# A change to a kernel

A Trainium2 kernel in raw Bass. Each change is traced through the code before it is run; then its result is given, and at the end why.

## The inputs

From the reference program:

~~~python
kernel_name = 'mk_prb_d1_jaxref_r4_85c1eb'
~~~

The reference program's inputs, by name, type and shape:

~~~text
L0_attn_x: float32 [4, 512, 512]
L0_attn_w_in: float32 [512, 2320]
L0_attn_conv_w: float32 [1280, 4]
L0_attn_conv_b: float32 [1280]
L0_attn_dt_bias: float32 [16]
L0_attn_A_log: float32 [16]
L0_attn_D: float32 [16]
L0_attn_norm_w: float32 [1024]
L0_attn_w_out: float32 [1024, 512]
L0_ffn_W1: float32 [2048, 512]
L0_ffn_W2: float32 [512, 2048]
L0_ffn_W3: float32 [2048, 512]
~~~

## The kernel

This version passes the check below. Parts that the changes do not touch are left out, as marked.

~~~python
import numpy as np
import concourse.bass as bass
from concourse import mybir
from contextlib import ExitStack
FP32, FP16, BF16, I32 = mybir.dt.float32, mybir.dt.float16, mybir.dt.bfloat16, mybir.dt.int32
ALU, ACT, AX = mybir.AluOpType, mybir.ActivationFunctionType, mybir.AxisListType
P = 128
NB, L, D = 4, 512, 512
KD = D // P
E, NH, HD, NS = 1024, 16, 64, 128
QE = E // P
CONV = E + 2 * NS
MC, MZ = CONV // P, E // P
TAPS = 4
NC = L // P
HF = 2048
JF = HF // P
EPS = 1e-5
HID = 2.0 ** -24
XS = 1024.0
NT = MC + MZ + 2 * JF
PARTS, W2R = 5, 4
AHEAD = 3
FREE_BANK = 3
DT = 2 * E + 2 * NS
B_TILE, C_TILE = QE, QE + 1
CONV_ORDER = [B_TILE, C_TILE] + list(range(QE))
G0 = 4
N_FRONT = MC + MZ
G1_PIECES = ((4, 8), (8, 12), (12, 16), (16, 18))
RING = (("1", 0), ("3", 0), ("1", 1), ("3", 1), ("1", 2), ("3", 2), ("1", 3), ("3", 3))
NRING = 5
RING_AT = {key: n for n, key in enumerate(RING)}
KC = 4
RAWS = 6
RAW_LEAD = 8
FIRST = ("B G1S C C0 DT C1 Z0 SUM C2 KA0 Z1 C3 K0 KA1 Z2 WOL C4 K1 KA2 Z3 C5 K2 KA3 Z4 C6 K3 KS Z5 C7 Z6 E0 Z7 F0 F1 "
         "A0").split()
FRONT = "CZCCZCZCZCZCPCZCZCPZ"
FIRST_AT = ([("WOQ", q, q // 2 + 1) for q in range(8)] + [("WOS", 0, 6)] + [("WOH", q, q // 2 + 7) for q in range(8)] +
            [("XL", 0, 14), ("HL", 0, 28), ("W2S", 0, 29)] +
            [("F", m, 4 * (m // 2) - 2 + m % 2) for m in range(2, JF)] + [("H", j, 30 + j) for j in range(JF)])
STEP_AT = {
    "T": (3, 7, 17, 26),
    "X": (3, 11, 18, 29),
    "S": (6, 12, 20, 27),
    "R": (8, 16, 24, 35),
    "E": (None, 6, 14, 22),
    "Y": (6, 14, 22, 32),
    "N": (8, 16, 24, 34),
    "Q": (8, 16, 24, 34),
    "V": (10, 18, 26, 36),
    "W": (12, 20, 28, 38),
}
PREP_AT = {"LN": 35, "XT": 40, "DT": 41, "SUM": 48}
def first_front():
    tokens = []
    for t in FIRST:
        head = t if t in ("G1S", "KS") or not t[-1].isdigit() else t[:-1]
        i = 0 if head == t else int(t[-1])
        tokens.append(("C", B_TILE) if t == "B" else ("C", C_TILE) if t == "C" else (head, i))
    return tokens
def make_schedule(b):
    tiles = [(k, j) for j in range(JF) for k in "AU"] + [("G", j) for j in range(JF)]
# ... lines 65 to 85 left out
    for at, _, item in sorted(steps):
        seq += tiles[n:at]
        n = max(n, at)
        seq.append(item)
    return seq + tiles[n:] + [("OUT", 0)]
WEIGHTS, EVICTED = ("C", "Z", "A", "U"), ("C", "Z", "A", "U", "H")
SCHEDULES = [make_schedule(b) for b in range(NB)]
STREAMS = [[key for key in s if key[0] in WEIGHTS] for s in SCHEDULES]
POS = [{key: n for n, key in enumerate(s)} for s in STREAMS]
LAST = SCHEDULES[NB - 1]
assert all(s == STREAMS[1] for s in STREAMS[1:])
def make_evictions():
    order = [(b, key) for b, s in enumerate(SCHEDULES) for key in s if key[0] in EVICTED]
    return {k: n for n, k in enumerate(order)}
EVICTION = make_evictions()
def make_banks(b):
    users = [key for key in SCHEDULES[b] if key[0] in WEIGHTS + ("F",)]
    return {key: ((4 + n, None) if n < 2 else ((n - 2) % 3, users[n - 3] if n >= 5 else None))
            for n, key in enumerate(users)}
BANKS = [make_banks(b) for b in range(NB)]
def make_tanhs(b):
    stream, keys = STREAMS[b], []
    for n, key in enumerate(stream):
        keys += [key] * (key[0] in "ZA") + [stream[n - 1]] * (n > 0 and stream[n - 1][0] == "C")
    return keys
TANH_KEYS = [make_tanhs(b) for b in range(NB)]
TANH = [{key: n for n, key in enumerate(keys)} for keys in TANH_KEYS]
NTANH = len(TANH[0])
C_ORDER = {i: n for n, i in enumerate(CONV_ORDER)}
class Signal:
    def __init__(self, sem, per_batch, start):
        self.sem, self.per_batch, self.start = sem, per_batch, start
    def at(self, nb, i):
        assert nb * self.per_batch + self.start + i >= 0
        return nb * self.per_batch + (self.start + i + 1)
class Steps:
    def __init__(self, sem):
        self.sem, self.n = sem, 0
    def step(self, ins):
        ins.then_inc(self.sem, 1)
        self.n += 1
        return self.n
def build(nc, x, w_in, w_dt, w1, w3, w2, w_out, conv_w, conv_b, dt_bias, a_log, d_cols, norm_w, consts, out):
    w2_mid = nc.dram_tensor("w2_mid", (P, JF, D), FP32, kind="Internal").ap()
    w2_parts = nc.dram_tensor("w2_parts", (JF, P, 2 * D), FP16, kind="Internal").ap()
    w_parts = nc.dram_tensor("w_parts", (NT, P, 2 * KD * P), FP16, kind="Internal").ap()
    cs_rows = nc.dram_tensor("cs_rows", (NB, NC, NH, P), FP32, kind="Internal").ap()
    ecs_rows = nc.dram_tensor("ecs_rows", (NB, NC, NH, P), FP32, kind="Internal").ap()
    ctx = ExitStack()
    with ctx:
        def sb(name, shape, dt=FP32):
            return ctx.enter_context(nc.sbuf_tensor(name, shape, dt))
        def sem(name):
            return ctx.enter_context(nc.semaphore(name))
        con = sb("con", [P, 4 * P])
        ident, tri_le, tri_gt, ones = (con[:, i * P:(i + 1) * P] for i in range(4))
# ... lines 142 to 155 left out
        pool_mark, first = sb("pool_mark", [P, 1]), sb("first", [P, 1])
# ... lines 157 to 160 left out
        used = [0]
        def view(words, dt=FP32):
            a = arena[:, used[0]:used[0] + words]
            used[0] += words
            return a if dt == FP32 else a.bitcast(dt)
        def cut(v, n):
            return v.rearrange("p (a b) -> p a b", a=n)
        def at(start, words):
            return arena[:, start:start + words]
        hid_at = used[0]
        hid_hi, hid_lo = cut(view(JF * L // 2, FP16), JF), cut(view(JF * L // 2, FP16), JF)
        XT = cut(view(MC * L), MC)
        gz = cut(view(MZ * L), MZ)
        csbc_at = used[0]
        csbc, Eb = cut(view(NH * P), NH), cut(view(NH * P), NH)
        Xdt_at = used[0]
        Xdt, Xdec, ecsb, state, t1, XD, y = (view(E) for _ in range(7))
        Bs, Gm = view(P), view(P)
        sqr, small = view(P), view(8)
        ssum, ytot, yhalf, yscl, yinv, nv, nr, ntmp = (small[:, i:i + 1] for i in range(8))
        row = view(1)
        w2_junk = view(D // 2, BF16)
        yh = cut(view(E // 2, FP16), QE)
        yl_at = used[0]
        yl = cut(view(E // 2, FP16), QE)
        raw_at = used[0]
        raw = [cut(view(KD * P), KD) for _ in range(2)]
        parts = [view(KD * P, FP16) for _ in range(PARTS)]
        part_hi = [cut(v[:, 0:KD * P], KD) for v in parts]
        part_lo = [cut(v[:, KD * P:2 * KD * P], KD) for v in parts]
        tb = [view(L) for _ in range(2)]
        acc_at = used[0]
        acc = [view(L) for _ in range(2)]
        hs_at = used[0]
        hs = [view(L) for _ in range(2)]
        w2s_at = used[0]
        w2s = [cut(view(D, FP16), 2) for _ in range(W2R)]
        xraw_at = used[0]
        xraw = cut(view(NC * D), NC)
        racc_at = used[0]
        racc = cut(view(NC * D), NC)
        xr_at = used[0]
        xr = [view(D) for _ in range(2)]
        W4 = NC * NH
        dr, de, du, dl, dm, dtv, av, cs_s, dec, tot = (view(W4) for _ in range(10))
        csT, ecsT = view(L)[0:NH, :], view(L)[0:NH, :]
        st = cut(view(NC * 6), NC)
        mv = cut(view(NC * 2), NC)
        lv, lr, lt, lm = (view(NC) for _ in range(4))
        rstd, nmr, rp1, nmr_cur, rp1_cur = (view(NC) for _ in range(5))
        assert used[0] <= arena_words
        TILE = KD * P
        CHUNK = 4 * TILE
        staged = at(hid_at, 2 * G0 * TILE + 8 * TILE).rearrange("p (n c) -> p n c", c=TILE)
        ring = [at(csbc_at, CHUNK), at(csbc_at + CHUNK, CHUNK)] + [at(Xdt_at + k * CHUNK, CHUNK) for k in range(3)]
        spare_at = Xdt_at + 3 * CHUNK
        ones16 = at(spare_at, P // 2).bitcast(BF16)
        wdt_raw = cut(at(spare_at + P // 2, KD * NH), KD)
        assert P // 2 + KD * NH <= E
        sq_act = at(xr_at, CHUNK // 2).bitcast(BF16)
        sq_pool = at(hs_at, CHUNK // 2).bitcast(BF16)
# ... lines 222 to 227 left out
        def front_raw(p):
            return raw[p] if p < 2 else staged[:, p - 2, :].rearrange("p (k m) -> p k m", k=KD)
        def raw_tile(p):
            return front_raw(p) if p < N_FRONT else raws[(p - N_FRONT) % RAWS]
        ps = ctx.enter_context(nc.psum_tensor("ps", [P, 8 * L], FP32))
        def bank(i, n=1):
            return ps[:, i * L:(i + n) * L]
# ... lines 235 to 247 left out
        d_xraw, d_cst, d_csbc, d_ecsb, d_out = sem("d_xraw"), sem("d_cst"), sem("d_csbc"), sem("d_ecsb"), sem("d_out")
# ... lines 249 to 260 left out
        def signal(name, per_batch, start=0):
            signals.append(Signal(sem(name), per_batch, start))
            return signals[-1]
# ... lines 264 to 273 left out
        ffn_evac = signal("ffn_evac", NC, NC)
        pe_x = signal("pe_x", NC)
        pe_b = signal("pe_b", NC)
        pe_g = signal("pe_g", NC)
        pe_off = signal("pe_off", NC - 1)
        pe_state = signal("pe_state", NC - 1)
        pe_diag = signal("pe_diag", NC, 1)
        pe_tot = signal("pe_tot", NC)
        pe_mean = signal("pe_mean", NC)
        pe_wout = signal("pe_wout", NC, 1)
        gm_ok = signal("gm_ok", NC)
        xdt_ok = signal("xdt_ok", NC)
        bs_ok = signal("bs_ok", NC)
        xd_ok = signal("xd_ok", NC)
        xdec_ok = signal("xdec_ok", NC - 1)
        esub_ok = signal("esub_ok", NC, 1)
        emin_ok = signal("emin_ok", NC)
        eexp_ok = signal("eexp_ok", NC)
        m_ok = signal("m_ok", NC)
        t1_ok = signal("t1_ok", NC - 1, 1)
        t2_ok = signal("t2_ok", NC - 1)
        state0_ok = signal("state0_ok", 1)
        sdec_ok = signal("sdec_ok", NC - 2)
        state_ok = signal("state_ok", NC - 2)
        diag_read = signal("diag_read", NC, 1)
        ygate_ok = signal("ygate_ok", NC)
        sq_ok = signal("sq_ok", NC)
        sqr_ok = signal("sqr_ok", NC)
        mean_read = signal("mean_read", NC)
        yscl_ok = signal("yscl_ok", NC)
        yh_ok = signal("yh_ok", NC)
        yl_ok = signal("yl_ok", NC)
        mamba_evac = signal("mamba_evac", NC, 1)
# ... lines 307 to 318 left out
        pe_cst = signal("pe_cst", 1)
        sums_ok = signal("sums_ok", 1)
        cst_ok = signal("cst_ok", 1)
        ecst_ok = signal("ecst_ok", 1)
        dve_steps, act_steps = sem("dve_steps"), sem("act_steps")
        N_PAR = 6
        def evicted(b, key):
            return evac.at(0, EVICTION[b, key])
        def weight_tile(key):
            kind, i = key
            return w1[i] if kind == "A" else w3[i]
        def group(p):
            return IN0 if p < G0 else IN1 if p < N_FRONT else W13
        def tile_bank(b, key):
            return bank(BANKS[b][key][0])
        def out_bank(c):
            return (bank(FREE_BANK), bank(FREE_BANK)) if c < NC - 1 else (bank(5), bank(5))
        block = ctx.enter_context(nc.Block())
        def load_raw(sp, p):
            q = p - N_FRONT
            if q >= RAWS:
                sp.wait_ge(w_lo.sem, w_lo.at(0, p - RAWS))
            elif q < 2:
                sp.wait_ge(w_lo.sem, w_lo.at(0, q))
            sp.dma_start(raws[q % RAWS].rearrange("p k m -> p (k m)"), weight_tile(STREAMS[0][p])).then_inc(d_raw[q % RAWS], 16)
        def load_w2_raw(sp, k):
            sp.wait_ge(w_lo.sem, w_lo.at(0, G0 - 2 + JF // 2 + k))
            for m in (2 * k, 2 * k + 1):
                sp.dma_start(w2_raw[m], w2[m]).then_inc(d_w2r[k], 16)
        def load_h(sp, j):
            if j >= W2R:
                sp.wait_ge(h_done, j - W2R + 1)
            sp.dma_start(h_raw[j % W2R], w2_mid[:, j, :]).then_inc(d_h[j % W2R], 16)
        def store_parts(sp, p):
            sp.wait_ge(w_lo.sem, w_lo.at(0, p))
            sp.dma_start(w_parts[POS[1][STREAMS[0][p]]], parts[p % PARTS]).then_inc(d_wst[p % PARTS], 16)
        def load_parts(sp, g):
            sp.wait_ge(tile_done.sem, tile_done.at(0, g - PARTS))
            if g < NT + PARTS:
                first = POS[0][STREAMS[1][g - NT]]
                sp.wait_ge(d_wst[g % PARTS], (NT // PARTS) * 16)
                sp.wait_ge(d_wst[first % PARTS], (first // PARTS + 1) * 16)
            sp.dma_start(parts[g % PARTS], w_parts[g % NT]).then_inc(d_parts[g % PARTS], 16)
        def load_w2(sp, b, j):
            sp.wait_ge(w2_used.sem, w2_used.at(b, j - W2R))
            sp.dma_start(w2s[j % W2R], w2_parts[j].rearrange("p (a d) -> p a d", a=2)).then_inc(d_w2s[j % W2R], 16)
        def load_ring(sp, n):
            what, k = RING[n]
            if n >= NRING:
                before, kb = RING[n - NRING]
                if before == "1":
                    sp.wait_ge(k_act, kb + 1)
                else:
                    sp.wait_ge(k_pool, 4 * (kb + 1))
            src = {"1": w1, "3": w3}[what]
            sp.dma_start(ring[n % NRING].rearrange("p (n c) -> p n c", n=4),
                         src[4 * k:4 * k + 4].rearrange("n p c -> p n c")).then_inc(d_ring[n % NRING], 16)
        @block.sync
        def _(sp):
# ... lines 378 to 392 left out
            for b in range(NB):
                for kind, i in SCHEDULES[b]:
# ... lines 395 to 397 left out
                            store_parts(sp, p + 1)
                        if b == 0 and 0 <= p + 1 - (G0 - 2 + JF // 2) < JF // 2:
                            load_w2_raw(sp, p + 1 - (G0 - 2 + JF // 2))
                        if b == 0 and N_FRONT <= p + RAW_LEAD < NT:
                            load_raw(sp, p + RAW_LEAD)
                        g = b * NT + p + PARTS - 1
                        if NT <= g < NB * NT:
                            load_parts(sp, g)
                    if kind == "K":
                        for n in range(NRING + 2 * i, min(NRING + 2 * i + 2, len(RING))):
                            load_ring(sp, n)
                    elif kind == "F":
                        sp.wait_ge(f_out_ok, i + 1)
                        sp.dma_start(w2_mid[i * 8:(i + 1) * 8].rearrange("a j d -> (a j) d"), w2m[i % 2]).then_inc(d_mid[i % 2], 16)
                    elif kind == "HL":
                        sp.wait_ge(esub_ok.sem, esub_ok.at(0, NC - 1))
                        for s in range(2):
                            sp.wait_ge(d_mid[s], 16 * (JF // 2))
                        for j in range(W2R):
                            load_h(sp, j)
                    elif kind == "H":
                        if i + W2R < JF:
                            load_h(sp, i + W2R)
                        sp.wait_ge(evac.sem, evicted(0, (kind, i)))
                        sp.dma_start(w2_parts[i].rearrange("p (a d) -> p a d", a=2), w2s[i % W2R]).then_inc(d_w2st[i % W2R], 16)
                    elif kind == "WOL":
                        sp.wait_ge(pe_xt.sem, pe_xt.at(0, NC - 1))
                        sp.dma_start(wo_raw, w_out.rearrange("(q p) d -> p q d", p=P)).then_inc(d_wo, 16)
                    elif kind == "XL":
                        if b == 0:
                            sp.wait_ge(wo_l, QE)
# ... lines 429 to 442 left out
        def three(out_ap, lhs, rhs, n):
            for i in range(n):
                for s, (a, c) in enumerate(((0, 0), (0, 1), (1, 0))):
                    ins = nc.tensor.matmul(out_ap, lhs(i, a), rhs(i, c), start=(i == 0 and s == 0),
                                           stop=(i == n - 1 and s == 2))
            return ins
        def xt_bank(nb, t):
            return bank(6 + t % 2) if nb else bank(4 + t)
        def pe_transposes(pe, nb, quarters=range(NC)):
            for t in quarters:
                pe.wait_ge(xn_ok.sem, xn_ok.at(nb, t))
                if t >= 2 and nb > 0:
                    pe.wait_ge(xl_ok.sem, xl_ok.at(nb, t - 2))
                for k in range(KD):
                    ins = nc.tensor.transpose(xt_bank(nb, t)[:, k * P:(k + 1) * P], xraw[:, t, k * P:(k + 1) * P], ident)
                ins.then_inc(pe_xt.sem, 1)
        def pe_dt_proj(pe, nb):
            if nb == 0:
                pe.wait_ge(wdt_l, 1)
            pe.wait_ge(xl_ok.sem, xl_ok.at(nb, NC - 1))
            xs, ws = (xh, xl), (wdt_hi, wdt_lo)
            for t in range(NC):
                ins = three(bank(6)[:, t * NH:(t + 1) * NH], lambda k, a: xs[a][:, k, t * P:(t + 1) * P],
                            lambda k, c: ws[c][:, k, :], KD)
            ins.then_inc(pe_dt.sem, 1)
        def pe_cumsums(pe, nb):
            pe.wait_ge(dt_a.sem, dt_a.at(nb, 0))
            nc.tensor.matmul(bank(7)[:, 0:W4], tri_le, av, start=True, stop=True)
            nc.tensor.matmul(bank(7)[:, W4:2 * W4], tri_gt, av, start=True, stop=True)
            nc.tensor.matmul(bank(7)[:, 2 * W4:3 * W4], ones, av, start=True, stop=True).then_inc(pe_sums.sem, 1)
            for t in range(NC):
                ins = nc.tensor.matmul(bank(6)[0:NH, t * P:(t + 1) * P], av[:, t * NH:(t + 1) * NH], tri_le,
                                       start=True, stop=True)
            ins.then_inc(pe_cst.sem, 1)
        def pe_norm(pe, lo, hi, done):
            nc.tensor.matmul(bank(FREE_BANK)[:, 0:hi - lo], ones, row_sq[:, lo:hi], start=True, stop=True).then_inc(done, 1)
        @block.tensor
        def _(pe):
# ... lines 481 to 487 left out
            for b in range(NB):
# ... lines 489 to 502 left out
                def project(key):
                    p = POS[b][key]
                    if b == 0:
                        pe.wait_ge(w_lo.sem, w_lo.at(0, p))
                        if p == 0:
                            pe.wait_ge(xl_ok.sem, xl_ok.at(0, NC - 1))
                    else:
                        pe.wait_ge(d_parts[p % PARTS], ((b - 1) * (NT // PARTS) + p // PARTS + 1) * 16)
                    to = claim(key)
                    w = (part_hi[p % PARTS], part_lo[p % PARTS])
                    three(to, lambda k, a: w[a][:, k, :], lambda k, c: xs[c][:, k, :], KD).then_inc(tile_done.sem, 1)
                for kind, i in SCHEDULES[b]:
# ... lines 515 to 522 left out
                    elif kind == "K":
# ... lines 524 to 533 left out
                        for k in range(KD):
                            ins = nc.tensor.matmul(bank(FREE_BANK), ones16,
                                                   sq_pool.rearrange("p (n k m) -> p n k m", n=4, k=KD)[:, :, k, :],
                                                   start=False, stop=(k == KD - 1))
                        ins.then_inc(k_sums, 1)
                    elif kind == "F":
                        to = claim((kind, i))
# ... lines 541 to 559 left out
                    elif kind == "T":
# ... lines 561 to 570 left out
                        for q in range(QE):
                            ins = nc.tensor.transpose(bank(4, 2)[:, q * P:(q + 1) * P], XT[:, q, cols], ident)
                        ins.then_inc(pe_x.sem, 1)
                        nc.tensor.transpose(bank(6)[:, 0:P], XT[:, B_TILE, cols], ident).then_inc(pe_b.sem, 1)
                        nc.tensor.matmul(bank(7)[:, 0:P], XT[:, B_TILE, cols], XT[:, C_TILE, cols],
                                         start=True, stop=True).then_inc(pe_g.sem, 1)
                    elif kind == "S":
                        pe.wait_ge(bs_ok.sem, bs_ok.at(b, c))
                        pe.wait_ge(gm_ok.sem, gm_ok.at(b, c))
                        if c > 0:
# ... lines 581 to 584 left out
                            for q in range(QE):
                                ins = nc.tensor.matmul(bank(6, 2)[:, q * P:(q + 1) * P], state[:, q * P:(q + 1) * P],
                                                       XT[:, C_TILE, cols], start=True, stop=True)
                            ins.then_inc(pe_off.sem, 1)
                        if c < NC - 1:
                            pe.wait_ge(xdec_ok.sem, xdec_ok.at(b, c))
                            for h in range(2):
                                ins = nc.tensor.matmul(bank(4 + h), Bs, Xdec[:, h * L:(h + 1) * L], start=True, stop=True)
                            ins.then_inc(pe_state.sem, 1)
                    elif kind == "Y":
                        pe.wait_ge(m_ok.sem, m_ok.at(b, c))
                        if c > 0:
                            pe.wait_ge(t1_ok.sem, t1_ok.at(b, c - 1))
                        for h in range(NH):
                            r, q = HD * (h % 2), h // 2
                            ins = nc.tensor.matmul(bank(6, 2)[r:r + HD, q * P:(q + 1) * P], Xdt[:, h * HD:(h + 1) * HD],
                                                   Eb[:, h, :], start=True, stop=True)
                        ins.then_inc(pe_diag.sem, 1)
                    elif kind == "N":
                        pe.wait_ge(sq_ok.sem, sq_ok.at(b, c))
# ... lines 605 to 608 left out
                        else:
                            pe.wait_ge(mamba_evac.sem, mamba_evac.at(b, c - 1))
                        nc.tensor.matmul(out_bank(c)[0][:, 0:1], ones, ssum, start=True, stop=True).then_inc(pe_tot.sem, 1)
                    elif kind == "V":
                        pe.wait_ge(sqr_ok.sem, sqr_ok.at(b, c))
# ... lines 614 to 621 left out
                    elif kind == "G":
# ... lines 623 to 628 left out
                        for t in (0, FREE_BANK, 1, 2):
# ... lines 630 to 633 left out
                            for s, (a, d) in enumerate(((0, 0), (0, 1), (1, 0))):
                                ins = nc.tensor.matmul(bank(t), hw[a][:, i, t * P:(t + 1) * P], w2s[i % W2R][:, d, :],
                                                       start=(i == 0 and s == 0), stop=(i == JF - 1 and s == 2),
                                                       skip_group_check=True)
                        ins.then_inc(w2_used.sem, 1)
                    elif kind == "XT":
                        pe.wait_ge(diag_read.sem, diag_read.at(b, NC - 1))
# ... lines 641 to 645 left out
        def act_xn(act, nb):
            act.wait_ge(ln_ok.sem, ln_ok.at(nb, 0))
            for t in range(NC):
                nc.scalar.activation(xraw[:, t, :], xraw[:, t, :], ACT.Identity, bias=nmr[:, t:t + 1],
                                     scale=rstd[:, t:t + 1]).then_inc(xn_ok.sem, 1)
        def act_xh(act, nb):
            for t in range(NC):
                act.wait_ge(pe_xt.sem, pe_xt.at(nb, t))
                nc.scalar.activation(xh[:, :, t * P:(t + 1) * P], xt_bank(nb, t).rearrange("p (k n) -> p k n", k=KD),
                                     ACT.Copy, scale=XS).then_inc(xh_ok.sem, 1)
        def act_dt(act, steps, nb):
            act.wait_ge(dt_raw.sem, dt_raw.at(nb, 0))
            k = steps.step(nc.scalar.activation(de, dr, ACT.Abs))
            act.wait_ge(steps.sem, k)
            nc.scalar.activation(de, de, ACT.Exp, scale=-1.0).then_inc(dt_exp.sem, 1)
            act.wait_ge(dt_u.sem, dt_u.at(nb, 0))
            nc.scalar.activation(dl, du, ACT.Ln).then_inc(dt_ln.sem, 1)
        def act_sums(act, steps, nb):
            act.wait_ge(pe_sums.sem, pe_sums.at(nb, 0))
            nc.scalar.activation(cs_s, bank(7)[:, 0:W4], ACT.Copy)
            nc.scalar.activation(dec, bank(7)[:, W4:2 * W4], ACT.Exp)
            nc.scalar.activation(tot, bank(7)[:, 2 * W4:3 * W4], ACT.Exp).then_inc(sums_ok.sem, 1)
            act.wait_ge(pe_cst.sem, pe_cst.at(nb, 0))
            if nb > 0:
                act.wait_ge(d_cst, nb * 32)
            nc.scalar.activation(csT, bank(6)[0:NH, :], ACT.Copy).then_inc(cst_ok.sem, 1)
            nc.scalar.activation(ecsT, bank(6)[0:NH, :], ACT.Exp).then_inc(ecst_ok.sem, 1)
            act.wait_ge(cst_ok.sem, cst_ok.at(nb, 0))
            act.dma_start(cs_rows[nb].rearrange("c h l -> h c l"), csT.rearrange("h (c l) -> h c l", c=NC)).then_inc(d_cst, 16)
            act.wait_ge(ecst_ok.sem, ecst_ok.at(nb, 0))
            act.dma_start(ecs_rows[nb].rearrange("c h l -> h c l"), ecsT.rearrange("h (c l) -> h c l", c=NC)).then_inc(d_cst, 16)
        @block.scalar
        def _(act):
            steps = Steps(act_steps)
            act.dma_start(con[:], consts[:, 0:4 * P]).then_inc(d_con, 16)
# ... lines 681 to 683 left out
            def square(junk, w, column, done):
                nc.scalar.activation(junk, w, ACT.Square, accum_out=row_sq[:, column:column + 1]).then_inc(done, 1)
# ... lines 686 to 691 left out
            act.wait_ge(sq_g0, 2)
            square(sq_act[:, 0:KD * NH], wdt_raw.rearrange("p k h -> p (k h)"), SQ_G0 + 2, sq_g0)
            act_xh(act, 0)
            def split_hi(p):
                if p < N_FRONT:
                    act.wait_ge(scale_g0 if p < G0 else scale_g1, 1)
                else:
                    act.wait_ge(d_raw[(p - N_FRONT) % RAWS], ((p - N_FRONT) // RAWS + 1) * 16)
                    act.wait_ge(scale_13, 1)
                act.wait_ge(tile_done.sem, tile_done.at(0, p - PARTS))
                if p >= PARTS:
                    act.wait_ge(d_wst[p % PARTS], (p // PARTS) * 16)
                n = group(p)
                nc.scalar.activation(part_hi[p % PARTS], raw_tile(p), ACT.Copy, scale=scl[:, n:n + 1]).then_inc(w_hi.sem, 1)
            for p in range(AHEAD):
                split_hi(p)
            nc.scalar.activation(wdt_hi[:], wdt_raw, ACT.Copy, scale=scl[:, IN0:IN0 + 1]).then_inc(wdt_h, 1)
            act.wait_ge(d_par, 16 * N_PAR)
            nc.scalar.activation(nega[:], nega[:], ACT.Exp).then_inc(alog_e, 1)
            for k in range(2):
                act.wait_ge(d_g1[k], 16)
                act.wait_ge(sq_g0 if k == 0 else sq_g1, 3 if k == 0 else k)
                square(sq_act, staged[:, G1_PIECES[k][0] - 2:G1_PIECES[k][1] - 2, :].rearrange("p n c -> p (n c)"), SQ_G1 + k, sq_g1)
            for b in range(NB):
                def tanh_slot(key):
                    n = TANH[b][key]
                    if n < 2:
                        if b > 0:
                            act.wait_ge(evac.sem, evicted(b - 1, STREAMS[b - 1][NT - 1]))
                        return tb[n % 2]
                    kind, i = TANH_KEYS[b][n - 2]
                    if kind == "C":
                        act.wait_ge(xt_done.sem, xt_done.at(b, C_ORDER[i]))
                    else:
                        act.wait_ge(evac.sem, evicted(b, (kind, i)))
                    return tb[n % 2]
                def finish(key):
# ... lines 729 to 731 left out
                    if kind == "C":
                        n = C_ORDER[i]
                        act.wait_ge(tile_done.sem, tile_done.at(b, p))
                        act.wait_ge(xt_done.sem, xt_done.at(b, max(n - 2, -1)))
                        if b == 1 and n < 2:
                            act.wait_ge(d_mid[n], 16 * (JF // 2))
                        nc.scalar.activation(acc[n % 2], src, ACT.Identity, scale=cw[:, i, TAPS - 1:TAPS],
                                             bias=cb[:, i:i + 1]).then_inc(acc_ok.sem, 1)
                    elif kind in "ZA":
                        slot = tanh_slot(key)
                        act.wait_ge(tile_done.sem, tile_done.at(b, p))
                        nc.scalar.activation(slot, src, ACT.Tanh, scale=(f_half if kind == "Z" else f_13)[:, 0:1]).then_inc(tanh_ok.sem, 1)
                    else:
                        if i == 0:
                            act.wait_ge(w2_used.sem, w2_used.at(b, -1))
                        act.wait_ge(evac.sem, evicted(b, key))
                        nc.scalar.activation(hid_hi[:, i, :], hs[i % 2], ACT.Copy).then_inc(hid_h.sem, 1)
                    if p > 0 and STREAMS[b][p - 1][0] == "C":
                        last = STREAMS[b][p - 1]
# ... lines 751 to 753 left out
                for kind, i in SCHEDULES[b]:
# ... lines 755 to 774 left out
                    elif kind == "F":
# ... lines 776 to 782 left out
                        elif i >= 2:
                            act.wait_ge(d_mid[i % 2], 16 * (i // 2))
                        nc.scalar.activation(w2m[i % 2], tile_bank(0, (kind, i)), ACT.Copy).then_inc(f_out_ok, 1)
                    elif kind == "H":
                        act.wait_ge(h_done, i + 1)
# ... lines 788 to 790 left out
                        else:
                            act.wait_ge(w2_used.sem, w2_used.at(0, i - W2R))
                            act.wait_ge(d_w2st[i % W2R], 16 * (i // W2R))
                        nc.scalar.activation(w2s[i % W2R][:, 0, :], bank(4), ACT.Copy, scale=f_had[:, 0:1]).then_inc(had_hi, 1)
                    elif kind == "WOQ":
                        act.wait_ge(d_wo, 16)
                        if i > 0:
                            act.wait_ge(sq_wo, i)
                        nc.scalar.activation(wo_junk, wo_raw[:, i, :], ACT.Square, scale=nw[:, i:i + 1],
                                             accum_out=row_sq[:, SQ_WO + i:SQ_WO + i + 1]).then_inc(sq_wo, 1)
                    elif kind == "WOH":
                        act.wait_ge(scale_wo, 1)
                        nc.scalar.activation(wo_hi[:, i, :], wo_raw[:, i, :], ACT.Copy, scale=nws[:, i:i + 1]).then_inc(wo_h, 1)
                    elif kind == "E":
                        if b == 0 and c == 0:
                            act.wait_ge(k_pool, 4 * KC)
                            act.wait_ge(k_act, KC)
                        elif b == 1 and c == 0:
                            act.wait_ge(h_done, JF)
                        act.wait_ge(d_cst, (b + 1) * 32)
                        act.wait_ge(esub_ok.sem, esub_ok.at(b, c - 1))
                        act.dma_start(csbc.rearrange("p h l -> p (h l)"),
                                      cs_rows[b, c].rearrange("h l -> (h l)").partition_broadcast(P)).then_inc(d_csbc, 16)
                        if c > 0:
                            act.wait_ge(t1_ok.sem, t1_ok.at(b, c - 2))
                            for r in range(2):
                                act.dma_start(ecsb[HD * r:HD * r + HD, :].rearrange("p (q l) -> p q l", q=QE),
                                              ecs_rows[b, c].rearrange("(q r) l -> r q l", r=2)[r].partition_broadcast(HD)).then_inc(d_ecsb, 16)
                    elif kind == "T":
                        if b == 0 and c == 0:
                            act.wait_ge(k_sums, KC)
                        act.wait_ge(mamba_evac.sem, mamba_evac.at(b, max(c - 2, -1)))
                        act.dma_start(xr[c % 2], x[b, c * P:(c + 1) * P, :]).then_inc(d_xr[c % 2], 16)
                        act.wait_ge(pe_b.sem, pe_b.at(b, c))
                        nc.scalar.activation(Bs, bank(6)[:, 0:P], ACT.Copy).then_inc(bs_ok.sem, 1)
                        act.wait_ge(diag_read.sem, diag_read.at(b, c - 1))
                        for q in range(QE):
                            ins = nc.scalar.activation(XD[:, q * P:(q + 1) * P], XT[:, q, c * P:(c + 1) * P], ACT.Copy,
                                                       scale=dcol[:, q:q + 1])
                        ins.then_inc(xd_ok.sem, 1)
                    elif kind == "X":
                        act.wait_ge(emin_ok.sem, emin_ok.at(b, c))
                        nc.scalar.activation(Eb, Eb, ACT.Exp).then_inc(eexp_ok.sem, 1)
                    elif kind == "S":
                        if c == 0:
                            act.wait_ge(pe_state.sem, pe_state.at(b, 0))
                            nc.scalar.activation(state, bank(4, 2), ACT.Copy).then_inc(state0_ok.sem, 1)
                    elif kind == "Y":
                        act.wait_ge(ygate_ok.sem, ygate_ok.at(b, c))
                        nc.scalar.activation(t1, y, ACT.Square, accum_out=ssum).then_inc(sq_ok.sem, 1)
                    elif kind == "N":
                        act.wait_ge(yscl_ok.sem, yscl_ok.at(b, c))
                        act.wait_ge(pe_wout.sem, pe_wout.at(b, c - 1))
                        nc.scalar.activation(yh, y.rearrange("p (q l) -> p q l", q=QE), ACT.Copy, scale=yscl).then_inc(yh_ok.sem, 1)
                    elif kind == "LN":
                        act_xn(act, i)
                    elif kind == "XT":
                        act_xh(act, i)
# ... lines 849 to 883 left out
        def dve_xl(dve, nb, quarters=range(NC)):
            for t in quarters:
                dve.wait_ge(xh_ok.sem, xh_ok.at(nb, t))
                nc.vector.scalar_tensor_tensor(out=xl[:, :, t * P:(t + 1) * P], in0=xt_bank(nb, t).rearrange("p (k n) -> p k n", k=KD),
                                               scalar=XS, in1=xh[:, :, t * P:(t + 1) * P], op0=ALU.mult,
                                               op1=ALU.subtract).then_inc(xl_ok.sem, 1)
        def heads(v):
            return v.rearrange("p (c h) -> p c h", c=NC)
        def dve_dt(dve, steps, nb):
# ... lines 893 to 896 left out
            dve.wait_ge(dt_exp.sem, dt_exp.at(nb, 0))
            nc.vector.tensor_scalar(du, de, 1.0, None, ALU.add).then_inc(dt_u.sem, 1)
            dve.wait_ge(dt_u.sem, dt_u.at(nb, 0))
            k = steps.step(nc.vector.scalar_tensor_tensor(out=de, in0=du, scalar=-1.0, in1=de, op0=ALU.add, op1=ALU.subtract))
# ... lines 901 to 911 left out
        def _(dve):
            steps = Steps(dve_steps)
            nc.vector.memset(row_sq[:], 2.0 ** -60).then_inc(guards, 1)
            def to_scale(n, sums, op):
                v, h = total[:, n:n + 1], half[:, n:n + 1]
                k = steps.step(nc.vector.tensor_reduce(out=v, in_=sums, axis=AX.X, op=op))
                dve.wait_ge(steps.sem, k)
                k = steps.step(nc.vector.tensor_scalar(h.bitcast(I32), v.bitcast(I32), 1, 0x3F800000, ALU.logical_shift_right,
                                                       ALU.bitwise_and))
                dve.wait_ge(steps.sem, k)
                steps.step(nc.vector.tensor_scalar(scl[:, n:n + 1].bitcast(I32), h.bitcast(I32), -1, 204 << 23, ALU.mult, ALU.add))
                k = steps.step(nc.vector.tensor_scalar(inv[:, n:n + 1].bitcast(I32), h.bitcast(I32), 1, 50 << 23, ALU.mult, ALU.add))
                dve.wait_ge(steps.sem, k)
# ... lines 925 to 943 left out
            def split_lo(p):
                dve.wait_ge(w_hi.sem, w_hi.at(0, p))
                n = group(p)
                nc.vector.scalar_tensor_tensor(out=part_lo[p % PARTS], in0=raw_tile(p), scalar=scl[:, n:n + 1],
                                               in1=part_hi[p % PARTS], op0=ALU.mult, op1=ALU.subtract).then_inc(w_lo.sem, 1)
            for p in range(AHEAD):
                split_lo(p)
            dve.wait_ge(wdt_h, 1)
            nc.vector.scalar_tensor_tensor(out=wdt_lo[:], in0=wdt_raw, scalar=scl[:, IN0:IN0 + 1], in1=wdt_hi[:],
                                           op0=ALU.mult, op1=ALU.subtract).then_inc(wdt_l, 1)
            dve.wait_ge(d_con, 16)
            steps.step(nc.vector.tensor_scalar(cmean[:], ones[:, 0:1], 1.0 / E, None, ALU.mult))
            nc.vector.tensor_copy(ones16, ones).then_inc(ones16_ok, 1)
            dve.wait_ge(alog_e, 1)
            steps.step(nc.vector.tensor_scalar(nega[:], nega[:], -1.0, None, ALU.mult))
            for b in range(NB):
                def silu_conv(key):
                    n = TANH[b][key]
                    dve.wait_ge(tanh_ok.sem, tanh_ok.at(b, n))
                    nc.vector.scalar_tensor_tensor(out=XT[:, key[1], :], in0=tb[n % 2], scalar=1.0,
                                                   in1=acc[C_ORDER[key[1]] % 2], op0=ALU.add,
                                                   op1=ALU.mult).then_inc(xt_done.sem, 1)
                def finish(key):
# ... lines 967 to 970 left out
                    if kind == "C":
# ... lines 972 to 978 left out
                        for s in range(1, TAPS):
# ... lines 980 to 982 left out
                            if s < TAPS - 1:
# ... lines 984 to 986 left out
                                dve.wait_ge(steps.sem, k)
                        ins.then_inc(evac.sem, 1)
                    elif kind == "Z":
                        dve.wait_ge(tanh_ok.sem, tanh_ok.at(b, tanh[key]))
                        nc.vector.scalar_tensor_tensor(out=gz[:, i, :], in0=tb[tanh[key] % 2], scalar=1.0, in1=src,
                                                       op0=ALU.add, op1=ALU.mult).then_inc(evac.sem, 1)
                    elif kind == "A":
                        dve.wait_ge(tanh_ok.sem, tanh_ok.at(b, tanh[key]))
                        dve.wait_ge(hid_l.sem, hid_l.at(b, max(i - 2, -1)))
                        nc.vector.scalar_tensor_tensor(out=hs[i % 2], in0=tb[tanh[key] % 2], scalar=1.0, in1=src,
                                                       op0=ALU.add, op1=ALU.mult).then_inc(evac.sem, 1)
# ... lines 998 to 1004 left out
                for kind, i in SCHEDULES[b]:
# ... lines 1006 to 1021 left out
                    elif kind == "K":
                        dve.wait_ge(k_sums, i + 1)
                        nc.vector.tensor_reduce(out=row_sq[:, SQ_13 + i:SQ_13 + i + 1], in_=bank(FREE_BANK), axis=AX.X,
                                                op=ALU.max).then_inc(k_read, 1)
                    elif kind == "KS":
                        dve.wait_ge(k_read, KC)
                        to_scale(W13, row_sq[:, SQ_13:SQ_13 + KC + 1], ALU.max)
                        k = steps.step(nc.vector.tensor_scalar(f_13[:], inv[:, W13:W13 + 1], 0.5 / XS, None, ALU.mult))
                        dve.wait_ge(steps.sem, k)
# ... lines 1031 to 1040 left out
                    elif kind == "H":
                        dve.wait_ge(had_hi, i + 1)
                        nc.vector.scalar_tensor_tensor(out=w2s[i % W2R][:, 1, :], in0=bank(4), scalar=f_had[:, 0:1],
                                                       in1=w2s[i % W2R][:, 0, :], op0=ALU.mult, op1=ALU.subtract).then_inc(evac.sem, 1)
                    elif kind == "WOS":
                        dve.wait_ge(sum_wo, 1)
# ... lines 1047 to 1049 left out
                    elif kind == "WOH":
                        dve.wait_ge(wo_h, i + 1)
                        nc.vector.scalar_tensor_tensor(out=wo_lo[:, i, :], in0=wo_raw[:, i, :], scalar=nws[:, i:i + 1],
                                                       in1=wo_hi[:, i, :], op0=ALU.mult, op1=ALU.subtract).then_inc(wo_l, 1)
                    elif kind == "T":
                        dve.wait_ge(pe_x.sem, pe_x.at(b, c))
                        nc.vector.tensor_tensor(Xdt.rearrange("p (h d) -> p h d", h=NH),
                                                bank(4, 2).rearrange("p (h d) -> p h d", h=NH),
                                                dtv[:, c * NH:(c + 1) * NH].unsqueeze(2).to_broadcast([P, NH, HD]),
                                                ALU.mult).then_inc(xdt_ok.sem, 1)
                        dve.wait_ge(pe_g.sem, pe_g.at(b, c))
                        nc.vector.tensor_tensor(Gm, bank(7)[:, 0:P], tri_le, ALU.mult).then_inc(gm_ok.sem, 1)
                    elif kind == "X":
                        dve.wait_ge(eexp_ok.sem, eexp_ok.at(b, c))
                        dve.wait_ge(gm_ok.sem, gm_ok.at(b, c))
                        nc.vector.tensor_tensor(Eb, Eb, Gm.unsqueeze(1).to_broadcast([P, NH, P]), ALU.mult).then_inc(m_ok.sem, 1)
                    elif kind == "S":
                        if c > 0:
                            dve.wait_ge(pe_off.sem, pe_off.at(b, c - 1))
                            dve.wait_ge(d_ecsb, (b * (NC - 1) + c) * 32)
                            nc.vector.tensor_tensor(t1, bank(6, 2), ecsb, ALU.mult).then_inc(t1_ok.sem, 1)
                    elif kind == "R":
                        if 0 < c < NC - 1:
                            dve.wait_ge(pe_state.sem, pe_state.at(b, c))
                            dve.wait_ge(sdec_ok.sem, sdec_ok.at(b, c - 1))
                            nc.vector.tensor_tensor(state, bank(4, 2), state, ALU.add).then_inc(state_ok.sem, 1)
                    elif kind == "Y":
                        dve.wait_ge(pe_diag.sem, pe_diag.at(b, c))
                        if c > 0:
                            dve.wait_ge(t2_ok.sem, t2_ok.at(b, c - 1))
                        else:
# ... lines 1081 to 1100 left out
                    elif kind == "V":
                        y3 = y.rearrange("p (q l) -> p q l", q=QE)
                        dve.wait_ge(yh_ok.sem, yh_ok.at(b, c))
                        nc.vector.scalar_tensor_tensor(out=yl, in0=y3, scalar=yscl, in1=yh, op0=ALU.mult,
                                                       op1=ALU.subtract).then_inc(yl_ok.sem, 1)
                        dve.wait_ge(pe_mean.sem, pe_mean.at(b, c))
                        nc.vector.tensor_scalar(nv, out_bank(c)[0][:, 1:2], EPS, None, ALU.add).then_inc(mean_read.sem, 1)
# ... lines 1108 to 1127 left out
                    elif kind == "OUT":
                        dve.wait_ge(w2_used.sem, w2_used.at(b, JF - 1))
                        dve.wait_ge(mamba_evac.sem, mamba_evac.at(b, NC - 1))
                        for t in range(NC):
                            nc.vector.scalar_tensor_tensor(out=racc[:, t, :], in0=bank(t), scalar=f_w2[:, 0:1],
                                                           in1=racc[:, t, :], op0=ALU.mult, op1=ALU.add).then_inc(ffn_evac.sem, 1)
        @block.gpsimd
        def _(pool):
            for b in range(NB):
                for kind, i in SCHEDULES[b]:
                    c = i
                    if kind == "U":
                        pool.wait_ge(hid_h.sem, hid_h.at(b, i))
                        nc.gpsimd.tensor_tensor(hid_lo[:, i, :], hs[i % 2], hid_hi[:, i, :], ALU.subtract).then_inc(hid_l.sem, 1)
                    elif kind == "KA":
                        n = RING_AT["3", i]
                        pool.wait_ge(d_ring[n % NRING], 16 * (n // NRING + 1))
                        if i > 0:
                            pool.wait_ge(k_sums, i)
                        for s in range(4):
                            piece = slice(s * TILE, (s + 1) * TILE)
                            nc.gpsimd.tensor_tensor(sq_pool[:, piece], ring[n % NRING][:, piece], ring[n % NRING][:, piece],
                                                    ALU.mult).then_inc(k_pool, 1)
                    elif kind == "E":
                        pool.wait_ge(d_csbc, (b * NC + (c + 1)) * 16)
                        pool.wait_ge(sums_ok.sem, sums_ok.at(b, 0))
                        pool.wait_ge(pe_diag.sem, pe_diag.at(b, c - 1))
                        nc.gpsimd.tensor_tensor(Eb, csbc, cs_s[:, c * NH:(c + 1) * NH].unsqueeze(2).to_broadcast([P, NH, P]),
                                                ALU.subtract).then_inc(esub_ok.sem, 1)
                        pool.wait_ge(esub_ok.sem, esub_ok.at(b, c))
                        nc.gpsimd.tensor_tensor(pool_mark[:], ones[:, 0:1], ones[:, 0:1], ALU.mult)
                        nc.gpsimd.tensor_scalar(Eb, Eb, 0.0, -3.0e38, ALU.min, ALU.max).then_inc(emin_ok.sem, 1)
                    elif kind == "T":
                        if c < NC - 1:
                            pool.wait_ge(xdt_ok.sem, xdt_ok.at(b, c))
                            nc.gpsimd.tensor_tensor(Xdec.rearrange("p (h d) -> p h d", h=NH), Xdt.rearrange("p (h d) -> p h d", h=NH),
                                                    dec[:, c * NH:(c + 1) * NH].unsqueeze(2).to_broadcast([P, NH, HD]),
                                                    ALU.mult).then_inc(xdec_ok.sem, 1)
                    elif kind == "S" and c > 0:
                        pool.wait_ge(t1_ok.sem, t1_ok.at(b, c - 1))
                        pool.wait_ge(xd_ok.sem, xd_ok.at(b, c))
                        nc.gpsimd.tensor_tensor(XD, XD, t1, ALU.add).then_inc(t2_ok.sem, 1)
                        if c < NC - 1:
                            nc.gpsimd.tensor_tensor(state.rearrange("p (h d) -> p h d", h=NH), state.rearrange("p (h d) -> p h d", h=NH),
                                                    tot[:, c * NH:(c + 1) * NH].unsqueeze(2).to_broadcast([P, NH, HD]),
                                                    ALU.mult).then_inc(sdec_ok.sem, 1)
def constants():
    k = np.arange(P)
    signs = 1.0 - 2.0 * (np.array([[bin(a & c).count("1") for c in k] for a in k]) % 2)
    sixteen = np.kron(signs[:16, :16], np.eye(8))
    return np.concatenate([np.eye(P), k[:, None] <= k[None, :], k[:, None] > k[None, :],
                           np.ones((P, P)), signs, sixteen], axis=1).astype(np.float32)
def kernel(L0_attn_x, L0_attn_w_in, L0_attn_conv_w, L0_attn_conv_b, L0_attn_dt_bias, L0_attn_A_log, L0_attn_D,
           L0_attn_norm_w, L0_attn_w_out, L0_ffn_W1, L0_ffn_W2, L0_ffn_W3):
# ... lines 1182 to 1185 left out
    def tiled(w, columns):
        return np.stack([w[:, col:col + P].reshape(KD, P, P).transpose(1, 0, 2).reshape(P, KD * P) for col in columns])
# ... lines 1188 to 1190 left out
    def shuffled(w):
        return w.reshape(JF, 8, 16, D).transpose(0, 2, 1, 3).reshape(HF, D).T
    arrays = {
        "x": con(L0_attn_x),
        "w_in": con(tiled(w_in, in_columns)),
        "w_dt": con(w_in[:, DT:DT + NH].reshape(KD, P, NH).transpose(1, 0, 2).reshape(P, KD * NH)),
        "w1": con(tiled(shuffled(np.asarray(L0_ffn_W1)), blocks)),
        "w3": con(tiled(shuffled(np.asarray(L0_ffn_W3)), blocks)),
# ... lines 1199 to 1209 left out
    args = [nc.dram_tensor(n, a.shape, mybir.dt.from_np(a.dtype), kind="ExternalInput").ap() for n, a in arrays.items()]
    out = nc.dram_tensor("out", (NB, L, D), FP32, kind="ExternalOutput").ap()
# ... lines 1212 to 1215 left out
~~~

## The check

Each version is built for the chip and then run in the instruction-level simulator with its race detector on. The run must end, and the outputs must be finite and agree with the reference within bounds. A version can fail by a data race, a semaphore race, a deadlock, NaN or inf, wrong values, a read of memory that it has not written, or a refusal by the build. The simulator fills memory that was never written with NaN and refuses most reads of bytes that still belong to an earlier tile.

## Change 1, to the kernel above

~~~diff
--- before.py
+++ after.py
@@ -46,6 +46,7 @@
     "S": (6, 12, 20, 27),
     "R": (8, 16, 24, 35),
     "E": (None, 6, 14, 22),
+    "D": (2, 9, 16, 24),
     "Y": (6, 14, 22, 32),
     "N": (8, 16, 24, 34),
     "Q": (8, 16, 24, 34),
@@ -202,7 +203,7 @@
         xr_at = used[0]
         xr = [view(D) for _ in range(2)]
         W4 = NC * NH
-        dr, de, du, dl, dm, dtv, av, cs_s, dec, tot = (view(W4) for _ in range(10))
+        dr, de, du, dl, dm, dtv, av, ncs, dec, tot = (view(W4) for _ in range(10))
         csT, ecsT = view(L)[0:NH, :], view(L)[0:NH, :]
         st = cut(view(NC * 6), NC)
         mv = cut(view(NC * 2), NC)
@@ -286,9 +287,7 @@
         bs_ok = signal("bs_ok", NC)
         xd_ok = signal("xd_ok", NC)
         xdec_ok = signal("xdec_ok", NC - 1)
-        esub_ok = signal("esub_ok", NC, 1)
-        emin_ok = signal("emin_ok", NC)
-        eexp_ok = signal("eexp_ok", NC)
+        eexp_ok = signal("eexp_ok", NC, 1)
         m_ok = signal("m_ok", NC)
         t1_ok = signal("t1_ok", NC - 1, 1)
         t2_ok = signal("t2_ok", NC - 1)
@@ -410,7 +409,7 @@
                         sp.wait_ge(f_out_ok, i + 1)
                         sp.dma_start(w2_mid[i * 8:(i + 1) * 8].rearrange("a j d -> (a j) d"), w2m[i % 2]).then_inc(d_mid[i % 2], 16)
                     elif kind == "HL":
-                        sp.wait_ge(esub_ok.sem, esub_ok.at(0, NC - 1))
+                        sp.wait_ge(eexp_ok.sem, eexp_ok.at(0, NC - 1))
                         for s in range(2):
                             sp.wait_ge(d_mid[s], 16 * (JF // 2))
                         for j in range(W2R):
@@ -662,7 +661,7 @@
             nc.scalar.activation(dl, du, ACT.Ln).then_inc(dt_ln.sem, 1)
         def act_sums(act, steps, nb):
             act.wait_ge(pe_sums.sem, pe_sums.at(nb, 0))
-            nc.scalar.activation(cs_s, bank(7)[:, 0:W4], ACT.Copy)
+            nc.scalar.activation(ncs, bank(7)[:, 0:W4], ACT.Copy, scale=-1.0)
             nc.scalar.activation(dec, bank(7)[:, W4:2 * W4], ACT.Exp)
             nc.scalar.activation(tot, bank(7)[:, 2 * W4:3 * W4], ACT.Exp).then_inc(sums_ok.sem, 1)
             act.wait_ge(pe_cst.sem, pe_cst.at(nb, 0))
@@ -808,7 +807,7 @@
                         elif b == 1 and c == 0:
                             act.wait_ge(h_done, JF)
                         act.wait_ge(d_cst, (b + 1) * 32)
-                        act.wait_ge(esub_ok.sem, esub_ok.at(b, c - 1))
+                        act.wait_ge(eexp_ok.sem, eexp_ok.at(b, c - 1))
                         act.dma_start(csbc.rearrange("p h l -> p (h l)"),
                                       cs_rows[b, c].rearrange("h l -> (h l)").partition_broadcast(P)).then_inc(d_csbc, 16)
                         if c > 0:
@@ -828,9 +827,13 @@
                             ins = nc.scalar.activation(XD[:, q * P:(q + 1) * P], XT[:, q, c * P:(c + 1) * P], ACT.Copy,
                                                        scale=dcol[:, q:q + 1])
                         ins.then_inc(xd_ok.sem, 1)
-                    elif kind == "X":
-                        act.wait_ge(emin_ok.sem, emin_ok.at(b, c))
-                        nc.scalar.activation(Eb, Eb, ACT.Exp).then_inc(eexp_ok.sem, 1)
+                    elif kind == "D":
+                        act.wait_ge(d_csbc, (b * NC + (c + 1)) * 16)
+                        act.wait_ge(sums_ok.sem, sums_ok.at(b, 0))
+                        act.wait_ge(pe_diag.sem, pe_diag.at(b, c - 1))
+                        for h in range(NH):
+                            ins = nc.scalar.activation(Eb[:, h, :], csbc[:, h, :], ACT.Exp, bias=ncs[:, c * NH + h:c * NH + h + 1])
+                        ins.then_inc(eexp_ok.sem, 1)
                     elif kind == "S":
                         if c == 0:
                             act.wait_ge(pe_state.sem, pe_state.at(b, 0))
@@ -1062,7 +1065,8 @@
                     elif kind == "X":
                         dve.wait_ge(eexp_ok.sem, eexp_ok.at(b, c))
                         dve.wait_ge(gm_ok.sem, gm_ok.at(b, c))
-                        nc.vector.tensor_tensor(Eb, Eb, Gm.unsqueeze(1).to_broadcast([P, NH, P]), ALU.mult).then_inc(m_ok.sem, 1)
+                        nc.vector.scalar_tensor_tensor(out=Eb, in0=Eb, scalar=1.0, in1=Gm.unsqueeze(1).to_broadcast([P, NH, P]),
+                                                       op0=ALU.min, op1=ALU.mult).then_inc(m_ok.sem, 1)
                     elif kind == "S":
                         if c > 0:
                             dve.wait_ge(pe_off.sem, pe_off.at(b, c - 1))
@@ -1148,15 +1152,6 @@
                             piece = slice(s * TILE, (s + 1) * TILE)
                             nc.gpsimd.tensor_tensor(sq_pool[:, piece], ring[n % NRING][:, piece], ring[n % NRING][:, piece],
                                                     ALU.mult).then_inc(k_pool, 1)
-                    elif kind == "E":
-                        pool.wait_ge(d_csbc, (b * NC + (c + 1)) * 16)
-                        pool.wait_ge(sums_ok.sem, sums_ok.at(b, 0))
-                        pool.wait_ge(pe_diag.sem, pe_diag.at(b, c - 1))
-                        nc.gpsimd.tensor_tensor(Eb, csbc, cs_s[:, c * NH:(c + 1) * NH].unsqueeze(2).to_broadcast([P, NH, P]),
-                                                ALU.subtract).then_inc(esub_ok.sem, 1)
-                        pool.wait_ge(esub_ok.sem, esub_ok.at(b, c))
-                        nc.gpsimd.tensor_tensor(pool_mark[:], ones[:, 0:1], ones[:, 0:1], ALU.mult)
-                        nc.gpsimd.tensor_scalar(Eb, Eb, 0.0, -3.0e38, ALU.min, ALU.max).then_inc(emin_ok.sem, 1)
                     elif kind == "T":
                         if c < NC - 1:
                             pool.wait_ge(xdt_ok.sem, xdt_ok.at(b, c))
~~~

### Trace

1. The hunks, in diff order.
- `STEP_AT` gains `"D": (2, 9, 16, 24)`, a new schedule kind.
- The fourth-to-last `W4` view is renamed from `cs_s` to `ncs`; sizes are unchanged.
- `esub_ok` and `emin_ok` go; `eexp_ok` becomes `signal("eexp_ok", NC, 1)`.
- SP's `HL` waits on `eexp_ok.at(0, NC - 1)`.
- `act_sums` writes `ncs` from bank 7 with `scale=-1.0`.
- ACT `E` waits on `eexp_ok.at(b, c - 1)` before refilling `csbc`.
- ACT `X` is replaced by `D`: three waits and 16 Exp activations from `csbc` into `Eb` with a `ncs` column as bias.
- DVE `X` becomes `scalar_tensor_tensor` with min 1.0, then mult by `Gm`.
- Pool `E` is removed with its waits on `d_csbc`, `sums_ok`, `pe_diag` and `esub_ok`.

2. Schedule positions. `make_schedule` is partly left out, so the placement of E0 in later batches is not visible; in batch 0 `FIRST` holds E0. For c=1..3 the order is E 6, D 9; E 14, D 16; E 22, D 24. Each D precedes its X: 2 before 3, 9 before 11, 16 before 18, 24 before 29. The kind "D" is distinct from "DT" and is not in `WEIGHTS` or `EVICTED`, so the weight streams and banks keep their order.

3. Does ACT block for ever at D? D1 waits `pe_diag.at(b, 0)`, incremented by PE at Y0, position 6. Y0 needs `m_ok(0)` from DVE X0 at 3, which needs `eexp_ok(0)` from D0 at 2. D2 at 16 needs Y1 at 14, which needs X1 at 11 and D1 at 9. D3 at 24 needs Y2 at 22, then X2 at 18 and D2 at 16. Each link points back in the schedule. D0 needs the previous batch's last `pe_diag`, from Y3 at 32 of that batch.

4. Counts. `eexp_ok.at(0,-1)` is 0·4+(1-1+1)=1, the seeded value; D0 raises it to 2, and `at(0,0)` is 2. In batch 1, `at(1,-1)` is 5, which is the seed plus four increments. The last, `at(3,3)`, is 17 = 1+16. The seeding lines are left out, but `Signal.start` and the `signals` list are the means that the other signals share. `d_csbc` at D1 in batch 0 is (0+2)·16=32. E2 issues only after `eexp_ok.at(0,1)`, so no later DMA can contribute to that wait.

5. `csbc` refill. E c+1 overwrites `csbc` while D c may read it? The increment sits on head 15's activation only. The Trainium skill's PSUM page calls ScalarE's queue strict FIFO and says that an engine-attached update fires on completion. The DMA waits on that update, so all 16 reads are past. At `HL`, SP waits for value 5, which is D3's increment, before loading `h_raw`. HL is at 28 and D3 at 24. This keeps the release of `csbc` that `esub_ok` gave.

6. `Eb` reuse. D c writes `Eb`; the previous readers and writer are DVE X c-1 and PE Y c-1. `act.wait_ge(pe_diag.sem, pe_diag.at(b, c - 1))` covers PE, and PE waited `m_ok` from DVE. In batch 0 `Eb` is also ring slot 1, since CHUNK = 2048 = NH·P. ACT itself waits `k_pool` 16 and `k_act` 4 at E0 before D0. Both ring readers are finished.

7. `ncs`. It is written in `act_sums`, and `sums_ok` is incremented by the third activation after it on the same FIFO engine; D waits for `sums_ok`. Rewriting it at SUM, position 48, follows D3 at 24, and in between ACT waits `ygate_ok(3)` at Y3, which DVE raises after its wait on `eexp_ok` at X3, so D3's reads are complete. The index `c * NH + h` reaches 63 of 64. The value is -cs for the partition and `csbc` holds cs along l, so the result is exp(cs_l - cs_p), with the sign of the former subtract.

8. Pool lost `sums_ok`, yet Pool `T` reads `dec` and Pool `S` reads `tot`. Is the write ordered before them? Pool T waits `xdt_ok`, from DVE. DVE earlier waited `tanh_ok` for the batch's conv tiles. In batch 0, C2 to C7 follow SUM in `FIRST`; in later batches SUM is at 48 of the previous batch, ahead of all conv tiles. Those ACT tanhs follow `act_sums` in ACT's queue, so DVE is past them before `Xdt`, and `xdt_ok` carries that to Pool. Pool S then follows Pool T or `t1_ok` from DVE, with the same history.

9. Pool also lost `pe_diag(c-1)`, which covered the rewrite of `Xdec` against PE's state matmuls. T1 is at 7 and S0 at 6; `xdt_ok(1)` depends on `pe_x(1)`, which PE raises after `pe_state(0)`. T2 at 17 follows S1 at 12. The next batch's T0 follows S2. PE matmuls complete in program order, so `xdt_ok` covers this.

10. ACT lost `emin_ok`, which told it that Pool was past its reads of `dec` and `tot`. `act_sums` rewrites both at 48. ACT Y3 at 32 waits `ygate_ok(3)`; DVE Y3 waits `t2_ok(2)` in index, the add of Pool S3, queued behind Pool T2 and S2. The skill's GPSIMD page warns that consecutive Pool instructions are no barrier between cores. Here, however, completion of S3's add needs every core, and each core takes its own instructions in order, so the earlier reads are finished. The chain t2, `ygate_ok`, ACT closes the rewrite.

11. Batch 0 overlays on the `Xdt` region. Pool T0 writes `Xdec`, inside ring slot 2, which ACT read for ("1",1) and Pool for ("3",3). DVE waited `k_sums` 4 at K3 before Xdt, and `xdt_ok` follows, so the vanished `d_csbc` wait is not needed.

12. Operands. Each activation reads [128,128] fp32 in SBUF with a [128,1] fp32 bias, which the ScalarE page allows. The DVE op has two SBUF inputs starting at partition 0; `in1` is the same broadcast as before and `out` equals `in0` element for element. No PSUM or Pool rule is touched.

13. Values. For l ≥ p the exponent is at most 0 up to rounding, and min 1.0 does nothing material. For l < p, `Gm` is zero by `tri_le`. The exponent is positive there, up to the chunk's total decay. Can Exp overflow? Above about 88.7 it gives +inf in `Eb`. The old code applied min 0 before Exp; the new one applies min 1.0 after, so inf becomes 1 and 1·0 = 0. No NaN forms, and the sum in Y stays finite. Underflow of large negatives gives 0, so the lost -3e38 bound changes nothing.

14. Whether inf really arises depends on `a_log`, `dt_bias` and x, whose values are not printed. A decay near 0.7 per step over 127 steps would come to about 89, so it is possible. The stated check demands finite outputs; an inf held only in `Eb` does not reach one.

15. Weighing. Ordering, counts and reuse close on named waits. The riskiest access is Pool T's read of `dec` without `sums_ok`, closed by `dve.wait_ge(tanh_ok.sem, tanh_ok.at(b, n))` ahead of `xdt_ok`. The remaining doubt is a transient inf in `Eb`, which `op0=ALU.min` removes before the product; a fault on it is possible, not certain. The forecast is a pass.

Verdict before the run: it passes the check (chance of passing: 71 in 100).

### Result

The version produced NaN or inf.

~~~text
NonfiniteError: dt.float32@arena_set+17536:[[45925, 128], [1, 128]]_acted has 4211 nonfinite elements, 25.701904296875%
~~~

## Trying a fix

Steps 13 to 15 found this overflow: `arena_set+17536` is `csbc[:, 1, :]` (17408 + 128), head 1's `ACT.Exp` input; 4211 of 16384 "acted" values are nonfinite. The change put min after Exp. A repair must clamp first; ACT's Relu, then negated Exp, keeps Pool out.

~~~diff
--- before.py
+++ after.py
@@ -204,5 +204,5 @@
         xr = [view(D) for _ in range(2)]
         W4 = NC * NH
-        dr, de, du, dl, dm, dtv, av, ncs, dec, tot = (view(W4) for _ in range(10))
+        dr, de, du, dl, dm, dtv, av, cs_s, dec, tot = (view(W4) for _ in range(10))
         csT, ecsT = view(L)[0:NH, :], view(L)[0:NH, :]
         st = cut(view(NC * 6), NC)
@@ -662,5 +662,5 @@
         def act_sums(act, steps, nb):
             act.wait_ge(pe_sums.sem, pe_sums.at(nb, 0))
-            nc.scalar.activation(ncs, bank(7)[:, 0:W4], ACT.Copy, scale=-1.0)
+            nc.scalar.activation(cs_s, bank(7)[:, 0:W4], ACT.Copy)
             nc.scalar.activation(dec, bank(7)[:, W4:2 * W4], ACT.Exp)
             nc.scalar.activation(tot, bank(7)[:, 2 * W4:3 * W4], ACT.Exp).then_inc(sums_ok.sem, 1)
@@ -833,6 +833,9 @@
                         act.wait_ge(pe_diag.sem, pe_diag.at(b, c - 1))
                         for h in range(NH):
-                            ins = nc.scalar.activation(Eb[:, h, :], csbc[:, h, :], ACT.Exp, bias=ncs[:, c * NH + h:c * NH + h + 1])
-                        ins.then_inc(eexp_ok.sem, 1)
+                            ins = nc.scalar.activation(Eb[:, h, :], csbc[:, h, :], ACT.Relu, scale=-1.0,
+                                                       bias=cs_s[:, c * NH + h:c * NH + h + 1])
+                        k = steps.step(ins)
+                        act.wait_ge(steps.sem, k)
+                        nc.scalar.activation(Eb, Eb, ACT.Exp, scale=-1.0).then_inc(eexp_ok.sem, 1)
                     elif kind == "S":
                         if c == 0:
~~~

Relu gives max(cs_p - cs_l, 0), so the negated Exp takes min(cs_l - cs_p, 0) and stays at or below 1. The bias needs +cs, hence the restored copy. `act_steps` gains one increment per chunk, counted by `steps`; `eexp_ok` still rises once, after every `csbc` read. Space is unchanged. The remaining risk is an ordering fault from Pool's lost waits, which the early stop may have hidden; steps 8 to 11 argue against one. Chance of passing: 84 in 100.

The patched version passed the check.

The run confirms that the clamp ahead of `Exp` passes the check; it was not run on a chip. The patch cures the fault. It gives up the single `Exp` activation per head and the negated `ncs`, and adds a wait of ACT on itself. The refill of `csbc` now also waits for the closing `Exp`, though `Relu` reads `csbc` last. The `op0=ALU.min` left in DVE `X` is redundant.

## Why change 1 failed

For this check the argument of `Exp` has to stay below overflow, over the elements that `Gm` masks too. The rule against an intermediate inf comes from the check's message. Before the change, Pool's `tensor_scalar(Eb, Eb, 0.0, -3.0e38, ALU.min, ALU.max)` kept it: ACT `X` waited for `emin_ok` before its `Exp`.

On a chip (not run) an inf would be cut to 1 by the min and multiplied by the zero in `Gm`. The Trainium skill's ScalarE page says that `exp` overflows far positive, but the min of an inf was not tried on the chip, so harm is unlikely rather than excluded.

The trace in hindsight. Step 14 dismissed the overflow with "an inf held only in `Eb` does not reach one", and step 15 leaned on the later min, while granting that a fault was possible. Step 14 assumed that only outputs are tested. Yet the check also lists "NaN or inf" among the failures without limiting it to outputs, and the message shows that an activation's result is tested too.

Whether the overflow arises depends on input values that are not printed. The Pool clamp that the change removed showed that positive arguments were expected there. That warranted weighing the moved clamp as the first risk, above the `dec` read that step 15 called the riskiest.

Two slips of counting: in step 1 `ncs` is third from last in its row of views, not fourth. In step 7 `sums_ok` rides on the second activation after the `ncs` write, not the third. Neither alters the result.

To carry over. When a change moves a clamp from before an `Exp` to after it, make sure that the `Exp` argument stays below overflow over the masked elements too, because this check reports an inf in an activation's result even where a later min and a zero mask would remove it.
